# A change to a kernel

A Trainium2 kernel in raw Bass. Each change is traced through the code before it is run; then its result is given, and at the end why.

## The inputs

From the reference program:

~~~python
kernel_name = 'mk_xattn_ffn_d1_seqx_r8_a53ef8'
~~~

The reference program's inputs, by name, type and shape:

~~~text
x: float32 [16, 256, 128]
ctx_1024: float32 [16, 64, 128]
mask_BxS2_ik0: int32 [16, 64]
L0_xattn_Wq: float32 [128, 128]
L0_xattn_Wk: float32 [128, 128]
L0_xattn_Wv: float32 [128, 128]
L0_xattn_Wo: float32 [128, 128]
L0_ffn_gate_w: float32 [8, 128]
L0_ffn_wi_gate: float32 [8, 512, 128]
L0_ffn_wi_up: float32 [8, 512, 128]
L0_ffn_wo: float32 [8, 128, 512]
~~~

## The kernel

This version passes the check below. Parts that the changes do not touch are left out, as marked.

~~~python
from contextlib import ExitStack
import concourse.bass as bass
import numpy as np
from concourse import mybir
F32 = mybir.dt.float32
F32R = mybir.dt.float32r
BF16 = mybir.dt.bfloat16
I32 = mybir.dt.int32
ALU = mybir.AluOpType
ACT = mybir.ActivationFunctionType
AX = mybir.AxisListType
P = 128
B, LQ, LK, D = 16, 256, 64, 128
HEADS, DPH = 16, 8
GROUPS, HG = 4, 4
TOKENS = B * LQ
TILES = TOKENS // P
E, F, TOPK = 8, 512, 2
CAP = int(TOKENS / E * 1.25)
ESLOTS = TOPK * CAP
SLOTS = E * ESLOTS
STILES = ESLOTS // P
ROW = 132
EPS = 1e-5
BIG = float(2.0 ** 127)
SCALE = DPH ** -0.5
ONE_ROW = 96
NROW = ONE_ROW + 1 + HEADS
FT = F // P
CHUNKS = [(0, 4), (4, 3), (7, 3)]
C_IDENT = 0
C_KMASK = C_IDENT + P
C_VMASK = C_KMASK + GROUPS * HG
C_REV = C_VMASK + 2 * P
C_BASE = C_REV + E
C_TRASH = C_BASE + TOPK * E
C_TOKEN = C_TRASH + TILES * TOPK
C_TRI = C_TOKEN + TILES
NCONST = C_TRI + P
# ... lines 40 to 64 left out
def program(nc, x, ctx, mask, wq, wk, wv, wo, gate, wgu, wdn, const, empty, zeros, out):
    slots = nc.dram_tensor("slots", [SLOTS + TOPK * TOKENS, ROW], F32, kind="Internal").ap()
    back = [nc.dram_tensor(f"back{k}", [TOKENS + ESLOTS, D], F32, kind="Internal").ap() for k in range(TOPK)]
    x_t = x.rearrange("(t p) d -> p t d", p=P)
    out_t = out.rearrange("(t p) d -> p t d", p=P)
    with ExitStack() as stack:
        def sb(name, shape, dt=F32, where=stack):
            return where.enter_context(nc.sbuf_tensor(name, shape, dt))
        def sem(name):
            return stack.enter_context(nc.semaphore(name))
        X = sb("X", [P, TILES, D])
        C = sb("C", [P, NCONST])
        W_RAW = [sb(f"w_raw{v}", [P, 2 * F + FT * D]) for v in range(2)]
        W_HI = [sb(f"w_hi{v}", [P, 2 * F], F32R) for v in range(2)]
        W_LO = [sb(f"w_lo{v}", [P, 2 * F], F32R) for v in range(2)]
        XL = [sb(f"xl{v}", [P, STILES, ROW]) for v in range(2)]
        IDX = [sb(f"idx{v}", [P, STILES], I32) for v in range(2)]
        part1 = ExitStack()
        def s1(name, shape, dt=F32):
            return sb(name, shape, dt, part1)
        TRI = s1("tri", [P, P], BF16)
        ONES = s1("ones", [P, P], BF16)
        CTX = s1("ctx", [P, B, LK])
        CTXM = s1("ctxm", [P, B, LK])
        CTX_HI = s1("ctx_hi", [P, B * LK], F32R)
        CTX_LO = s1("ctx_lo", [P, B * LK], F32R)
        MASKI = s1("maski", [P, B, LK], I32)
        MASKF = s1("maskf", [P, B, LK])
        ANY = s1("any", [P, B])
        NW = D + GROUPS * 96
        WQK = s1("wqk", [P, NW])
        WQK_HI = s1("wqk_hi", [P, NW], F32R)
        WQK_LO = s1("wqk_lo", [P, NW], F32R)
        SEL_HI = s1("sel_hi", [P, GROUPS, 3, 32], F32R)
        SEL_LO = s1("sel_lo", [P, GROUPS, 3, 32], F32R)
        WV = s1("wv", [P, D])
        WO = s1("wo", [P, D])
        GATE = s1("gate", [P, E])
        KC = s1("kc", [P, B, GROUPS, LK])
        VALL = s1("vall", [P, B, D])
        STATS = s1("stats", [P, TILES, 6])
        MV = s1("mv", [P, TILES, 2])
        VE = s1("ve", [P, TILES])
        RSTD = s1("rstd", [P, TILES])
        HALF = s1("half", [P, TILES])
        XN = [s1(f"xn{v}", [P, 2, D]) for v in range(2)]
        XT_HI = [s1(f"xt_hi{v}", [P, LQ], F32R) for v in range(2)]
        XT_LO = [s1(f"xt_lo{v}", [P, LQ], F32R) for v in range(2)]
        Q_HI = s1("q_hi", [P, LQ], F32R)
        Q_LO = s1("q_lo", [P, LQ], F32R)
        QS = [s1(f"qs{v}", [P, GROUPS, LQ], F32R) for v in range(2)]
        KS = [s1(f"ks{v}", [P, GROUPS, HG * LK], F32R) for v in range(2)]
        V2 = [s1(f"v2{v}", [P, 2, GROUPS, 32]) for v in range(2)]
        MNEG = [s1(f"mneg{v}", [P, 2, 1 + HEADS]) for v in range(2)]
        PROBS = [s1(f"probs{v}", [P, GROUPS, 2, LQ]) for v in range(2)]
        LOGD = s1("logd", [P, LQ])
        GUESS = s1("guess", [P, LQ])
        ERR = s1("err", [P, LQ])
        RNEG = s1("rneg", [P, LQ])
        AT = s1("at", [P, LQ])
# ... lines 125 to 128 left out
        RALL = s1("rall", [P, TILES, ROW])
        RN = [s1(f"rn{v}", [P, 2, D]) for v in range(2)]
        X2T = [s1(f"x2t{v}", [P, LQ]) for v in range(2)]
        ROWS = [s1(f"rows{v}", [P, 2, ROW]) for v in range(2)]
        LOGIT = s1("logit", [P, 4, E])
# ... lines 134 to 137 left out
        TOP = s1("top", [P, TOPK, 4])
        CODE = s1("code", [P, TOPK, 4])
        OH = s1("oh", [P, 4, TOPK, E], BF16)
        SEEN = s1("seen", [P, TOPK * E], BF16)
        SEENF = s1("seenf", [P, TOPK * E])
        ADDED = s1("added", [P, TOPK * E])
        DELTA = s1("delta", [P, 4])
        EXPD = s1("expd", [P, 4])
        DEN = s1("den", [P, 4])
        RK = s1("rk", [P, 4, TOPK])
        SB = s1("sb", [P, 4, TOPK])
        OKAY = s1("okay", [P, 4, TOPK])
        SLOTF = s1("slotf", [P, 4, TOPK])
        SLOT = [s1(f"slot{v}", [P, 2 * TOPK], I32) for v in range(2)]
        part1.close()
        part2 = ExitStack()
        def s2(name, shape, dt=F32):
            return sb(name, shape, dt, part2)
        EX_HI = [s2(f"ex_hi{v}", [P, ESLOTS], F32R) for v in range(2)]
        EX_LO = [s2(f"ex_lo{v}", [P, ESLOTS], F32R) for v in range(2)]
        SG = [s2(f"sg{v}", [P, 512]) for v in range(2)]
        H = [s2(f"h{v}", [P, FT, 512]) for v in range(2)]
        YS = [s2(f"ys{v}", [P, 4, D]) for v in range(2)]
        part2.close()
        part3 = ExitStack()
        FB = [[sb(f"fb{k}{q}", [P, 8, D], F32, part3) for q in range(4)] for k in range(TOPK)]
        part3.close()
        BANK = [stack.enter_context(nc.psum_tensor(f"bank{i}", [P, 512], F32)) for i in range(8)]
        MX, ST, QP, DEN_PS, M0, M1 = BANK[0:2], BANK[2:4], BANK[4], BANK[5], BANK[6], BANK[7]
        OUT_PS = ST[1]
        K_PS = [MX[0], MX[1], QP, DEN_PS]
        GATE_PS, UP_PS, TB, Y_PS = BANK[0:2], BANK[2:4], BANK[4:6], BANK[6:8]
        const_in, mask_in, ctx_in, w_in = sem("const_in"), sem("mask_in"), sem("ctx_in"), sem("w_in")
# ... lines 171 to 173 left out
        raw_in = [sem(f"raw_in{v}") for v in range(2)]
# ... lines 175 to 185 left out
        mx_full, m_ready, mt_full, aug_ready = sem("mx_full"), sem("m_ready"), sem("mt_full"), sem("aug_ready")
        st_full, p_ready, den_full, pv_full = sem("st_full"), sem("p_ready"), sem("den_full"), sem("pv_full")
        logd_ready, guess_ready, newton_step = sem("logd_ready"), sem("guess_ready"), sem("newton_step")
# ... lines 189 to 194 left out
        rows_kept = sem("rows_kept")
        sent = [sem(f"sent{v}") for v in range(2)]
        xl_in = [sem(f"xl_in{v}") for v in range(2)]
        w_hi_ready, w_ready = sem("w_hi_ready"), sem("w_ready")
        tb_full, ex_hi_ready, ex_ready, idx_ready = sem("tb_full"), sem("ex_hi_ready"), sem("ex_ready"), sem("idx_ready")
        g_full, u_full = sem("g_full"), sem("u_full")
        sg_ready, h_ready, dn_full, y_ready = sem("sg_ready"), sem("h_ready"), sem("dn_full"), sem("y_ready")
        returned = [sem(f"returned{v}") for v in range(2)]
        fb_in = [sem(f"fb_in{q}") for q in range(4)]
        add_step, out_ready, stored = sem("add_step"), sem("out_ready"), sem("stored")
        IDENT = C[:, C_IDENT:C_IDENT + P]
        KMASK = C[:, C_KMASK:C_VMASK]
        VMASK = C[:, C_VMASK:C_REV].rearrange("p (s g c) -> p s g c", s=2, g=GROUPS)
        def over_batches(eng, step):
            for i in range(-1, 8):
                step(0, i)
            with eng.Fori(4, 7) as it:
                step(it, 0)
                step(it, 1)
            for i in range(14, B + 6):
                step(0, i)
        def has(it, off, ahead):
            return not isinstance(it, int) or 0 <= off + ahead < B
        def wait(eng, s, value):
            if not isinstance(value, int) or value > 0:
                eng.wait_ge(s, value)
        def held(eng, value):
            return value if isinstance(value, int) else eng.to_reg(value)
        def over_experts(eng, pair):
            pair(0, False)
            with eng.Fori(1, E // 2 - 1) as it:
                pair(it, False)
            pair(E // 2 - 1, True)
        RETURNS = [[sum(CHUNKS[m % 3][1] for m in range(n) if m % 2 == w) for w in range(2)] for n in range(7)]
        block = stack.enter_context(nc.Block())
        @block.sync
        def _(sp):
# ... lines 232 to 238 left out
            sp.dma_start(C[:], const).then_inc(const_in, 16)
            sp.dma_start(WO[:], wo).then_inc(w_in, 16)
            sp.dma_start(GATE[:], gate).then_inc(w_in, 16)
            sp.wait_ge(setup, 5)
            sp.wait_ge(pool_setup, 1)
            for g in range(GROUPS):
                sp.dma_start(KC[ONE_ROW:ONE_ROW + 1, :, g, :], MASKF[ONE_ROW:ONE_ROW + 1]).then_inc(ext_in, 16)
            for e in range(E):
                sp.dma_start(slots[e * ESLOTS:(e + 1) * ESLOTS, :], empty).then_inc(filled, 16)
            for k in range(TOPK):
                for q in range(TOKENS // 1024):
                    sp.dma_start(back[k][q * 1024:(q + 1) * 1024, :], zeros).then_inc(filled, 16)
            for v in range(2):
                sp.dma_start(W_RAW[v][:, 0:2 * F], wgu[v]).then_inc(raw_in[v], 16)
                sp.dma_start(W_RAW[v][:, 2 * F:], wdn[v]).then_inc(raw_in[v], 16)
            for v in range(2):
                sp.wait_ge(sent[v], 64 * (B // 2))
            for v in range(2):
                sp.dma_start(XL[v][:], slots[v * ESLOTS:(v + 1) * ESLOTS, :].rearrange("(t p) c -> p t c", p=P)
                             ).then_inc(xl_in[v], 16)
            def pair(it, last):
                for v in range(2):
                    if last:
                        continue
                    sp.wait_ge(y_ready, 6 * it + 3 * v + 3)
                    e = 2 * it + (v + 2)
                    sp.dma_start(W_RAW[v][:, 0:2 * F], wgu[bass.ds(e, 1)].rearrange("a p f -> (a p) f")).then_inc(raw_in[v], 16)
                    sp.dma_start(W_RAW[v][:, 2 * F:], wdn[bass.ds(e, 1)].rearrange("a p f -> (a p) f")).then_inc(raw_in[v], 16)
                    sp.dma_start(XL[v][:], slots[bass.ds(e * ESLOTS, ESLOTS), :].rearrange("(t p) c -> p t c", p=P)
                                 ).then_inc(xl_in[v], 16)
            over_experts(sp, pair)
            for v in range(2):
                sp.wait_ge(returned[v], 16 * 10 * (E // 2))
            for q in range(4):
                for k in range(TOPK):
                    sp.dma_start(FB[k][q][:], back[k][q * 1024:(q + 1) * 1024, :].rearrange("(t p) d -> p t d", p=P)
                                 ).then_inc(fb_in[q], 16)
            for q in range(4):
                sp.wait_ge(out_ready, q + 1)
                sp.dma_start(out_t[:, 8 * q:8 * q + 8, :], X[:, 8 * q:8 * q + 8, :]).then_inc(stored, 16)
            sp.wait_ge(stored, 64)
        @block.gpsimd
        def _(pool):
# ... lines 282 to 301 left out
            nc.gpsimd.tensor_copy(TRI[:], C[:, C_TRI:C_TRI + P])
            nc.gpsimd.tensor_copy(RALL[:, :, D + 2], C[:, C_TOKEN:C_TOKEN + TILES]).then_inc(pool_setup, 1)
            def inverse_deviation(part, tiles):
                pool.wait_ge(ve_ready, part)
                nc.gpsimd.tensor_tensor(RSTD[:, tiles], VE[:, tiles], HALF[:, tiles], ALU.pow).then_inc(rstd_ready, 1)
# ... lines 307 to 311 left out
            def spread_keys(it, off, c):
                i = 2 * it + (off + c)
                v = (off + c) % 2
                wait(pool, st_full, 4 * i - 4)
                nc.gpsimd.tensor_tensor(
                    KS[v][0:NROW].rearrange("p g (h k) -> p g h k", h=HG),
                    KC[0:NROW, bass.ds(i, 1)].rearrange("p a g k -> p (a g) k").unsqueeze(2).to_broadcast([NROW, GROUPS, HG, LK]),
                    KMASK[0:NROW].rearrange("p (g h) -> p g h", g=GROUPS).unsqueeze(3).to_broadcast([NROW, GROUPS, HG, LK]),
                    ALU.mult).then_inc(ks_ready, 1)
            def spread_values(it, off):
                i = 2 * it + off
                wait(pool, pv_full, i - 1)
                nc.gpsimd.tensor_tensor(
                    V2[off % 2][:].rearrange("p s g c -> p s (g c)"),
                    VALL[:, bass.ds(i, 1), :].to_broadcast([P, 2, D]),
                    VMASK.rearrange("p s g c -> p s (g c)"), ALU.mult).then_inc(v2_ready, 1)
            def inverse_deviation2(it, off):
                i, u = 2 * it + off, off % 2
                wait(pool, ve2_ready, i - 1)
                nc.gpsimd.tensor_tensor(RSTD2[u][:], VE2[u][:], HALF[:, 0:2], ALU.pow).then_inc(rstd2_ready, 1)
            def send(it, off, t):
                u = off % 2
                for k in range(TOPK):
                    nc.gpsimd.indirect_dma_start(
                        out=slots[:, :], out_offset=bass.IndirectOffsetOnAxis(ap=SLOT[u][:, TOPK * t + k:TOPK * t + k + 1], axis=0),
                        in_=ROWS[u][:, t, :], in_offset=None).then_inc(sent[u], 16)
            def step(it, off):
                i, u = 2 * it + off, off % 2
                late = isinstance(it, int) and off > B
                if has(it, off, -2) and not late:
                    inverse_deviation2(it, off)
                if has(it, off, -6):
                    ready = held(pool, i - 5)
                    pool.wait_ge(filled, 16 * (E + TOPK * TOKENS // 1024))
                    pool.wait_ge(slot_ready, ready)
                    pool.wait_ge(rows_ready, ready)
                    send(it, off, 0)
                if has(it, off, -2) and late:
                    inverse_deviation2(it, off)
                if has(it, off, 1):
                    spread_keys(it, off, 1)
                if isinstance(it, int) and off == -1:
                    inverse_deviation(2, slice(8, TILES))
                if has(it, off, 0):
                    spread_values(it, off)
                if has(it, off, -6):
                    send(it, off, 1)
            over_batches(pool, step)
            def split_weights(e, v, loads):
                loaded, used = held(pool, 32 * loads), held(pool, 12 * e - 12)
                pool.wait_ge(const_in, 16)
                pool.wait_ge(raw_in[v], loaded)
                wait(pool, u_full, used)
                nc.gpsimd.tensor_copy(W_HI[v][:], W_RAW[v][:, 0:2 * F]).then_inc(w_hi_ready, 1)
                pool.wait_ge(w_hi_ready, e + 1)
                nc.gpsimd.tensor_tensor(W_LO[v][:], W_RAW[v][:, 0:2 * F], W_HI[v][:].bitcast(F32), ALU.subtract
                                        ).then_inc(w_ready, 1)
# ... lines 369 to 387 left out
        def _(act):
            nc.scalar.preload_act_table_set("natural_log_exp_and_others")
            for q in range(4):
                act.dma_start(X[:, 8 * q:8 * q + 8, :], x_t[:, 8 * q:8 * q + 8, :]).then_inc(x_in[q], 16)
            act.wait_ge(wqk_in, 32)
            nc.scalar.copy(WQK_HI[:], WQK[:]).then_inc(wsplit, 1)
            act.wait_ge(setup, 3)
            nc.scalar.copy(CTX_HI[:], CTXM[:].rearrange("p b k -> p (b k)")).then_inc(ctx_split, 1)
            for n in range(8):
                g, half = n // 2, n % 2
                act.wait_ge(k_full, n + 1)
                nc.scalar.copy(KC[0:96, 8 * half:8 * half + 8, g, :].bitcast(F32R),
                               K_PS[n % 4][0:96, :].rearrange("p (b k) -> p b k", k=LK)).then_inc(k_hi, 1)
            for n in range(4):
                act.wait_ge(v_full, n + 1)
                nc.scalar.copy(VALL[:, 4 * n:4 * n + 4, :], ST[n % 2][:].rearrange("p (b d) -> p b d", d=D)).then_inc(v_used, 1)
            def exps(it, off, c, j):
                i = 2 * it + (off + c)
                act.wait_ge(st_full, 4 * i + (j + 1))
                if j == 0:
                    wait(act, pv_full, i - 1)
                nc.scalar.activation(PROBS[(off + c) % 2][:, j].rearrange("p s q -> p (s q)"), ST[j % 2][:], ACT.Exp
                                     ).then_inc(p_ready, 1)
            def stack_queries(it, off, h):
                i, u = 2 * it + off, off % 2
                act.wait_ge(sel_full, 2 * i + (3 + h))
                if h == 0:
                    wait(act, st_full, 4 * i)
                nc.scalar.copy(QS[1 - u][0:96, 2 * h:2 * h + 2, :].rearrange("p g q -> p (g q)"), QP[0:96, :]).then_inc(qs_ready, 1)
            def step(it, off):
                i, u = 2 * it + off, off % 2
                if isinstance(it, int) and off in (B, B + 1):
                    act.wait_ge(raw_in[off - B], 32)
                    nc.scalar.copy(W_HI[off - B][:], W_RAW[off - B][:, 0:2 * F]).then_inc(w_hi_ready, 1)
                if u == 1 and has(it, off, -5):
                    act.wait_ge(delta_ready, it + ((off - 5) // 2 + 1))
                    nc.scalar.activation(EXPD[:], DELTA[:], ACT.Exp).then_inc(expd_ready, 1)
                if has(it, off, 1):
                    act.wait_ge(tx_full, i + 2)
                    wait(act, q_full, i)
                    nc.scalar.copy(XT_HI[1 - u][:], M0[:, 0:LQ]).then_inc(xth_ready, 1)
                if has(it, off, -1):
                    exps(it, off, -1, 2)
                if has(it, off, -6):
                    act.wait_ge(slot_ready, i - 5)
                    act.wait_ge(rows_kept, i - 5)
                    wait(act, sent[u], 64 * it + 64 * ((off - 6) // 2))
                    nc.scalar.copy(ROWS[u][:], RALL[:, bass.ds(2 * i - 12, 2), :]).then_inc(rows_ready, 1)
                if has(it, off, -1):
                    exps(it, off, -1, 3)
                if has(it, off, 1):
                    act.wait_ge(q_full, i + 2)
                    nc.scalar.mul(Q_HI[:], M0[:, 0:LQ], SCALE).then_inc(qhi_ready, 1)
                if has(it, off, -2):
                    act.wait_ge(tx2_full, i - 1)
                    nc.scalar.copy(X2T[u][:], M1[:, 0:LQ]).then_inc(x2t_ready, 1)
                    nc.scalar.copy(RALL[:, bass.ds(2 * i - 4, 2), 0:D], RN[u][:]).then_inc(rows_kept, 1)
                if has(it, off, -1):
                    act.wait_ge(den_full, i)
                    nc.scalar.activation(LOGD[:], DEN_PS[:, 0:LQ], ACT.Ln).then_inc(logd_ready, 1)
                if has(it, off, -1):
                    act.wait_ge(logd_ready, i)
                    nc.scalar.activation(GUESS[:], LOGD[:], ACT.Exp, scale=-1.0).then_inc(guess_ready, 1)
                if has(it, off, 1):
                    stack_queries(it, off, 0)
                if has(it, off, 0):
                    act.wait_ge(mt_full, i + 1)
                    nc.scalar.copy(QS[u][ONE_ROW:NROW, :, :],
                                   M0[0:1 + HEADS, 0:LQ].unsqueeze(1).to_broadcast([1 + HEADS, GROUPS, LQ])).then_inc(aug_ready, 1)
                if has(it, off, 1):
                    stack_queries(it, off, 1)
                if has(it, off, 0):
                    exps(it, off, 0, 0)
                    exps(it, off, 0, 1)
            over_batches(act, step)
            def slots_hi(tn, v):
                for c, (t0, nt) in enumerate(CHUNKS):
                    act.wait_ge(tb_full, tn + (c + 1))
                    nc.scalar.copy(EX_HI[v][:, t0 * P:(t0 + nt) * P], TB[(3 * v + c) % 2][:, 0:nt * P]).then_inc(ex_hi_ready, 1)
            slots_hi(0, 0)
            def pair(it, last):
                for v in range(2):
                    for c, (t0, nt) in enumerate(CHUNKS):
                        for f in range(FT):
                            m = 12 * v + 4 * c + f
                            act.wait_ge(g_full, 24 * it + (m + 1))
                            wait(act, h_ready, 24 * it + (m - 1))
                            nc.scalar.activation(SG[m % 2][:, 0:nt * P], GATE_PS[m % 2][:, 0:nt * P], ACT.Silu).then_inc(sg_ready, 1)
                    if not (last and v == 1):
                        slots_hi(6 * it + (3 * v + 3), 1 - v)
            over_experts(act, pair)
        @block.tensor
        def _(pe):
            def product3(ps, hi, lo, m_hi, m_lo):
                nc.tensor.matmul(ps, hi, m_hi, start=True, stop=False)
                nc.tensor.matmul(ps, lo, m_hi, start=False, stop=False)
                return nc.tensor.matmul(ps, hi, m_lo, start=False, stop=True)
# ... lines 485 to 505 left out
            def row_scores(it, off, m):
                i, u = 2 * it + off, off % 2
                t, b = m // 2, m % 2
                if m == 0:
                    pe.wait_ge(qs_ready, 2 * i + 2)
                    pe.wait_ge(ks_ready, i + 1)
                wait(pe, m_ready, 4 * i + (m - 1))
                for gg in range(2):
                    g = 2 * b + gg
                    mm = nc.tensor.matmul(MX[b][:, gg * HG * LK:(gg + 1) * HG * LK],
                                          QS[u][0:ONE_ROW + 1, g, t * P:(t + 1) * P], KS[u][0:ONE_ROW + 1, g, :],
                                          start=True, stop=True)
                mm.then_inc(mx_full, 1)
            def scores(it, off, c, j):
                i, u = 2 * it + (off + c), (off + c) % 2
                if j == 0:
                    pe.wait_ge(aug_ready, i + 1)
                wait(pe, p_ready, 4 * i + (j - 1))
                for s in range(2):
                    mm = nc.tensor.matmul(ST[j % 2][:, s * LQ:(s + 1) * LQ], KS[u][0:NROW, j, s * P:(s + 1) * P],
                                          QS[u][0:NROW, j, :], start=True, stop=True)
                mm.then_inc(st_full, 1)
            def select(it, off, h):
                i = 2 * it + off
                if h == 0:
                    pe.wait_ge(qlo_ready, i + 2)
                wait(pe, qs_ready, 2 * i + (2 + h))
                if h == 0 and off % 2 == 1 and has(it, off, -5):
                    pe.wait_ge(rk_used, it + ((off - 5) // 2 + 1))
                for gg in range(2):
                    g = 2 * h + gg
                    ps = QP[0:96, gg * LQ:(gg + 1) * LQ]
                    nc.tensor.matmul(ps, SEL_HI[:, g].rearrange("p a c -> p (a c)"), Q_HI[:], start=True, stop=False)
                    mm = nc.tensor.matmul(ps, SEL_LO[:, g].rearrange("p a c -> p (a c)"), Q_LO[:], start=False, stop=True)
                mm.then_inc(sel_full, 1)
            def values(it, off, what):
                v = (off + 1) % 2
                for s in range(2):
                    for g in range(GROUPS):
                        w = V2[v][:, s, g, :] if what == 0 else VMASK[:, s, g, :]
                        mm = nc.tensor.matmul((OUT_PS, DEN_PS)[what][32 * g:32 * g + 32, 0:LQ], w,
                                              PROBS[v][:, g, s, :], start=(s == 0), stop=(s == 1))
                return mm
            def step(it, off):
                i, u = 2 * it + off, off % 2
                if has(it, off, 1):
                    pe.wait_ge(xn_ready, i + 2)
                    wait(pe, qlo_ready, i + 1)
                    for t in range(2):
                        mm = nc.tensor.transpose(M0[:, t * P:(t + 1) * P], XN[1 - u][:, t, :], IDENT)
                    mm.then_inc(tx_full, 1)
                if has(it, off, 0):
                    row_scores(it, off, 0)
# ... lines 559 to 570 left out
                    nc.tensor.matmul(ranks, ONES[:], SEEN[:].unsqueeze(1).to_broadcast([P, 4, n]),
                                     start=False, stop=True, skip_group_check=True).then_inc(rk_full, 1)
                if has(it, off, -1):
                    scores(it, off, -1, 3)
                if has(it, off, 0):
                    row_scores(it, off, 1)
                if has(it, off, 1):
                    pe.wait_ge(xtl_ready, i + 2)
                    product3(M0[:, 0:LQ], WQK_HI[:, 0:D], WQK_LO[:, 0:D], XT_HI[1 - u][:], XT_LO[1 - u][:]).then_inc(q_full, 1)
                if has(it, off, 0):
                    row_scores(it, off, 2)
                if has(it, off, -1):
                    pe.wait_ge(p_ready, 4 * i)
                    wait(pe, at_ready, i - 1)
                    values(it, off, 1).then_inc(den_full, 1)
                if has(it, off, 0):
                    row_scores(it, off, 3)
                if has(it, off, -2):
                    pe.wait_ge(rn_ready, i - 1)
                    pe.wait_ge(x1_ready, i - 1)
                    for t in range(2):
                        mm = nc.tensor.transpose(M1[:, t * P:(t + 1) * P], RN[u][:, t, :], IDENT)
                    mm.then_inc(tx2_full, 1)
                if has(it, off, 1):
                    select(it, off, 0)
                if has(it, off, -1):
                    pe.wait_ge(v2_ready, i)
                    values(it, off, 0).then_inc(pv_full, 1)
                if has(it, off, -2):
                    pe.wait_ge(x2t_ready, i - 1)
                    for t in range(2):
                        mm = nc.tensor.matmul(M1[:, t * E:(t + 1) * E], X2T[u][:, t * P:(t + 1) * P], GATE[:], start=True, stop=True)
                    mm.then_inc(lg_full, 1)
                if has(it, off, 0):
                    pe.wait_ge(m_ready, 4 * i + 4)
                    for t in range(2):
                        mm = nc.tensor.transpose(M0[0:1 + HEADS, t * P:(t + 1) * P], MNEG[u][:, t, :], IDENT)
                    mm.then_inc(mt_full, 1)
                if has(it, off, 1):
                    select(it, off, 1)
                if has(it, off, -1):
                    pe.wait_ge(at_ready, i)
                    if has(it, off, -2):
                        pe.wait_ge(logit_ready, i - 1)
                    for t in range(2):
                        mm = nc.tensor.matmul(M1[:, t * D:(t + 1) * D], AT[:, t * P:(t + 1) * P], WO[:], start=True, stop=True)
                    mm.then_inc(wo_full, 1)
                if has(it, off, 0):
                    scores(it, off, 0, 0)
                    scores(it, off, 0, 1)
            over_batches(pe, step)
            def turn_slots(tn, loads, v, chunks):
                pe.wait_ge(xl_in[v], 16 * loads)
                for c in chunks:
                    t0, nt = CHUNKS[c]
                    wait(pe, ex_ready, tn + (c - 1))
                    for t in range(nt):
                        mm = nc.tensor.transpose(TB[(3 * v + c) % 2][:, t * P:(t + 1) * P], XL[v][:, t0 + t, 0:D], IDENT)
                    mm.then_inc(tb_full, 1)
            def down(it, n, v, nt):
                pe.wait_ge(h_ready, 24 * it + 4 * (n + 1))
                if n >= 2 or not isinstance(it, int):
                    wait(pe, y_ready, 6 * it + (n - 1))
                for t in range(nt):
                    for f in range(FT):
                        mm = nc.tensor.matmul(Y_PS[n % 2][:, t * D:(t + 1) * D], H[n % 2][:, f, t * P:(t + 1) * P],
                                              W_RAW[v][:, 2 * F + f * D:2 * F + (f + 1) * D], start=(f == 0), stop=(f == FT - 1))
                mm.then_inc(dn_full, 1)
# ... lines 639 to 662 left out
        def _(dve):
# ... lines 664 to 679 left out
            def statistics(first, last):
                for t in range(first, last):
                    if t % 8 == 0:
                        dve.wait_ge(x_in[t // 8], 16)
                    ins = nc.vector.bn_stats(STATS[:, t, :], X[:, t, :])
                return ins
            def mean_and_variance(first, last, steps):
                dve.wait_ge(setup, steps)
                for t in range(first, last):
                    ins = nc.vector.bn_aggr(MV[:, t, :], STATS[:, t, :])
                ins.then_inc(setup, 1)
                dve.wait_ge(setup, steps + 1)
                nc.vector.tensor_scalar(VE[:, first:last], MV[:, first:last, 1], EPS, None, ALU.add).then_inc(ve_ready, 1)
# ... lines 693 to 704 left out
            def norm(i, v):
                if not isinstance(i, int) or i >= 4:
                    dve.wait_ge(rstd_ready, 2)
                wait(dve, tx_full, i - 1)
                for t in range(2):
                    tile = 2 * i + t
                    ins = nc.vector.tensor_scalar(
                        XN[v][:, t, :], X[:, bass.ds(tile, 1), :].rearrange("p a d -> p (a d)"),
                        MV[:, bass.ds(tile, 1), 0], RSTD[:, bass.ds(tile, 1)], ALU.subtract, ALU.mult)
                ins.then_inc(xn_ready, 1)
            dve.wait_ge(rstd_ready, 1)
            norm(0, 0)
            ROUTE = 20
            def row_max(it, off, m):
                i, u = 2 * it + off, off % 2
                t, b = m // 2, m % 2
                dve.wait_ge(mx_full, 4 * i + (m + 1))
                if m == 0:
                    wait(dve, mt_full, i - 1)
                nc.vector.tensor_reduce(MNEG[u][:, t, 1 + 8 * b:9 + 8 * b], MX[b][:].rearrange("p (h k) -> p h k", k=LK),
                                        AX.X, ALU.max, negate=True).then_inc(m_ready, 1)
            def link(r, step):
                dve.wait_ge(route_step, ROUTE * r + step)
# ... lines 728 to 761 left out
            def place(r, part):
                oh = OH[:].rearrange("p t k e -> p t (k e)")
                base = C[:, C_BASE:C_TRASH].unsqueeze(1).to_broadcast([P, 4, TOPK * E])
                spare = C[:, bass.ds(8 * r + C_TRASH, 4 * TOPK)].rearrange("p (t k) -> p t k", k=TOPK)
                first = RALL[:, bass.ds(4 * r, 4), D]
                second = RALL[:, bass.ds(4 * r, 4), D + 1]
                if part == 0:
                    dve.wait_ge(expd_ready, r + 1)
                    nc.vector.tensor_scalar(DEN[:], EXPD[:], 1.0, None, ALU.add).then_inc(route_step, 1)
                    dve.wait_ge(oh_ready, r + 1)
                    nc.vector.tensor_tensor(R2[:], oh, base, ALU.mult).then_inc(route_step, 1)
                elif part == 1:
                    link(r, 12)
                    nc.vector.reciprocal(first, DEN[:]).then_inc(route_step, 1)
                    nc.vector.tensor_reduce(SB[:], R2[:].rearrange("p t (k e) -> p t k e", k=TOPK), AX.X, ALU.add).then_inc(route_step, 1)
                elif part == 2:
                    link(r, 13)
                    nc.vector.tensor_tensor(second, EXPD[:], first, ALU.mult)
                    nc.vector.tensor_reduce(ADDED[:], OH[:].rearrange("p t k e -> p (k e) t"), AX.X, ALU.add).then_inc(route_step, 1)
                elif part == 3:
                    link(r, 15)
                    nc.vector.tensor_tensor(SEENF[:], SEENF[:], ADDED[:], ALU.add).then_inc(route_step, 1)
                elif part == 4:
                    dve.wait_ge(rk_full, r + 1)
                    nc.vector.tensor_tensor(R3[:], QP[:, 0:4 * TOPK * E].rearrange("p (t n) -> p t n", t=4), oh, ALU.mult).then_inc(rk_used, 1)
                elif part == 5:
                    dve.wait_ge(rk_used, r + 1)
                    nc.vector.tensor_reduce(RK[:], R3[:].rearrange("p t (k e) -> p t k e", k=TOPK), AX.X, ALU.add).then_inc(route_step, 1)
                    link(r, 16)
                    nc.vector.tensor_copy(SEEN[:], SEENF[:])
                elif part == 6:
                    link(r, 17)
                    nc.vector.tensor_scalar(OKAY[:], RK[:], float(CAP), None, ALU.is_lt)
                    nc.vector.tensor_tensor(SLOTF[:], SB[:], RK[:], ALU.add).then_inc(route_step, 1)
                elif part == 7:
                    link(r, 18)
                    nc.vector.tensor_tensor(SLOTF[:], SLOTF[:], spare, ALU.subtract).then_inc(route_step, 1)
                elif part == 8:
                    link(r, 19)
                    nc.vector.tensor_tensor(SLOTF[:], SLOTF[:], OKAY[:], ALU.mult).then_inc(route_step, 1)
            def routing(it, off, part):
                if off % 2 == 0 and has(it, off, -4):
                    choose(it + (off - 4) // 2, part)
                elif off % 2 == 1 and has(it, off, -5):
                    place(it + (off - 5) // 2, part)
            def step(it, off):
                i, u = 2 * it + off, off % 2
                if isinstance(it, int) and off in (B, B + 1):
                    dve.wait_ge(w_hi_ready, off - B + 1)
                    nc.vector.tensor_tensor(W_LO[off - B][:], W_RAW[off - B][:, 0:2 * F], W_HI[off - B][:].bitcast(F32), ALU.subtract
                                            ).then_inc(w_ready, 1)
                if has(it, off, 0):
                    row_max(it, off, 0)
                routing(it, off, 0)
                if has(it, off, -2):
                    there = held(dve, 2 * i - 3)
                    dve.wait_ge(x_in[3], 16)
                    dve.wait_ge(ln2_step, there)
                    for t in range(2):
                        ins = nc.vector.bn_aggr(MV2[u][:, t, :], STATS2[u][:, t, :])
                    ins.then_inc(ln2_step, 1)
                if has(it, off, 1):
                    dve.wait_ge(xth_ready, i + 2)
                    nc.vector.tensor_tensor(XT_LO[1 - u][:], M0[:, 0:LQ], XT_HI[1 - u][:].bitcast(F32), ALU.subtract).then_inc(xtl_ready, 1)
                if has(it, off, -2):
                    dve.wait_ge(ln2_step, 2 * i - 2)
                    nc.vector.tensor_scalar(VE2[u][:], MV2[u][:, :, 1], EPS, None, ALU.add).then_inc(ve2_ready, 1)
                routing(it, off, 1)
                if has(it, off, 0):
                    row_max(it, off, 1)
                routing(it, off, 2)
                if has(it, off, 1):
                    dve.wait_ge(qhi_ready, i + 2)
                    wait(dve, sel_full, 2 * i + 2)
                    nc.vector.scalar_tensor_tensor(out=Q_LO[:], in0=M0[:, 0:LQ], scalar=SCALE, in1=Q_HI[:].bitcast(F32),
                                                   op0=ALU.mult, op1=ALU.subtract).then_inc(qlo_ready, 1)
                routing(it, off, 3)
                if has(it, off, 0):
                    row_max(it, off, 2)
                if has(it, off, -2):
                    dve.wait_ge(rstd2_ready, i - 1)
                    wait(dve, rows_kept, i - 3)
                    for t in range(2):
                        ins = nc.vector.tensor_scalar(
                            RN[u][:, t, :], X[:, bass.ds(2 * i + (t - 4), 1), :].rearrange("p a d -> p (a d)"),
                            MV2[u][:, t, 0:1], RSTD2[u][:, t:t + 1], ALU.subtract, ALU.mult)
                    ins.then_inc(rn_ready, 1)
                routing(it, off, 4)
                if has(it, off, 2):
                    norm(2 * it + (off + 2), u)
                routing(it, off, 5)
                if has(it, off, 0):
                    row_max(it, off, 3)
                routing(it, off, 6)
                if has(it, off, -1):
                    dve.wait_ge(guess_ready, i)
                    nc.vector.tensor_tensor(ERR[:], DEN_PS[:, 0:LQ], GUESS[:], ALU.mult).then_inc(newton_step, 1)
                routing(it, off, 7)
                if has(it, off, -1):
# ... lines 861 to 896 left out
            def slots_lo(tn, v):
                for c, (t0, nt) in enumerate(CHUNKS):
                    cols = slice(t0 * P, (t0 + nt) * P)
                    dve.wait_ge(ex_hi_ready, tn + (c + 1))
                    nc.vector.tensor_tensor(EX_LO[v][:, cols], TB[(3 * v + c) % 2][:, 0:nt * P], EX_HI[v][:, cols].bitcast(F32),
                                            ALU.subtract).then_inc(ex_ready, 1)
            def tokens_of(v, loads):
                dve.wait_ge(xl_in[v], 16 * loads)
                nc.vector.tensor_copy(IDX[v][:], XL[v][:, :, D + 2]).then_inc(idx_ready, 1)
            def weigh(it, n, v):
                t0, nt = CHUNKS[n % 3]
                dve.wait_ge(dn_full, 6 * it + (n + 1))
                wait(dve, returned[n % 2], 160 * it + 16 * RETURNS[n][n % 2])
                for t in range(nt):
                    k = (t0 + t) * P // CAP
                    ins = nc.vector.tensor_scalar(YS[n % 2][:, t, :], Y_PS[n % 2][:, t * D:(t + 1) * D],
                                                  XL[v][:, t0 + t, D + k:D + k + 1], None, ALU.mult)
                ins.then_inc(y_ready, 1)
            slots_lo(0, 0)
            tokens_of(0, 1)
            def pair(it, last):
                for v in range(2):
# ... lines 919 to 933 left out
                    if not (last and v == 1):
                        for w in range(2):
                            wait(dve, returned[w], 160 * it + 16 * RETURNS[3 * v][w])
                        tokens_of(1 - v, it + (v + 1))
            over_experts(dve, pair)
            for q in range(4):
                dve.wait_ge(fb_in[q], 32)
                xv = X[:, 8 * q:8 * q + 8, :]
                nc.vector.tensor_tensor(FB[0][q][:], FB[0][q][:], FB[1][q][:], ALU.add).then_inc(add_step, 1)
                dve.wait_ge(add_step, q + 1)
                nc.vector.tensor_tensor(xv, xv, FB[0][q][:], ALU.add).then_inc(out_ready, 1)
def kernel(**inputs):
    import concourse.bacc as bacc
    from concourse.bass_utils import run_bass_kernel_spmd
    a = {k: np.asarray(v) for k, v in inputs.items()}
    const, empty, zeros = constants()
    def stacked(w):
        g = w.reshape(D, GROUPS, 1, 32)
        return np.ascontiguousarray(np.broadcast_to(g, (D, GROUPS, 3, 32)).reshape(D, GROUPS * 96))
    wg, wu, wd = (a["L0_ffn_" + n] for n in ("wi_gate", "wi_up", "wo"))
    arrays = {
        "x": np.ascontiguousarray(a["x"].reshape(TOKENS, D)),
        "ctx": np.ascontiguousarray(a["ctx_1024"].transpose(2, 0, 1)),
        "mask": np.ascontiguousarray(a["mask_BxS2_ik0"]),
        "wq": a["L0_xattn_Wq"],
        "wk": stacked(a["L0_xattn_Wk"]),
        "wv": a["L0_xattn_Wv"],
        "wo": a["L0_xattn_Wo"],
        "gate": np.ascontiguousarray(a["L0_ffn_gate_w"].T),
        "wgu": np.ascontiguousarray(np.concatenate([wg.transpose(0, 2, 1), wu.transpose(0, 2, 1)], axis=2)),
        "wdn": np.ascontiguousarray(wd.transpose(0, 2, 1).reshape(E, FT, P, D).transpose(0, 2, 1, 3).reshape(E, P, FT * D)),
        "const": const,
        "empty": empty,
        "zeros": zeros,
    }
    nc = bacc.Bacc("TRN2", target_bir_lowering=False, num_devices=1)
    args = [nc.dram_tensor(f"in_{n}", v.shape, mybir.dt.from_np(v.dtype), kind="ExternalInput").ap() for n, v in arrays.items()]
    args.append(nc.dram_tensor("out", (TOKENS, D), F32, kind="ExternalOutput").ap())
    program(nc, *args)
    r = run_bass_kernel_spmd(nc, [{f"in_{n}": v for n, v in arrays.items()}], core_ids=[0])
    return r.results[0]["out"].reshape(B, LQ, D)
~~~

## The check

Each version is built for the chip and then run in the instruction-level simulator with its race detector on. The run must end, and the outputs must be finite and agree with the reference within bounds. A version can fail by a data race, a semaphore race, a deadlock, NaN or inf, wrong values, a read of memory that it has not written, or a refusal by the build. The simulator fills memory that was never written with NaN and refuses most reads of bytes that still belong to an earlier tile. The race detector takes semaphore waits and drains, with what follows from them, as order. Queue order serves between TensorE's matmuls and transposes, except in the row-tile case below; on another engine it does not order a compute instruction's write after an earlier compute instruction's read, whatever the distance. It also counts as data races, when nothing orders them, two engines on one PSUM bank and 32-partition quadrant, reads included; two matmuls from different row tiles of one tiling mode into one bank and quadrant; and two Pool instructions in which different Q7 cores both read or both write the same 16 partitions, the cores being counted from each operand's start partition. A wait on an engine's compute instruction covers its earlier compute instructions. Most reads of SBUF or PSUM bytes last written under another tensor's name are refused, padding included.

## Change 1, to the kernel above

~~~diff
--- before.py
+++ after.py
@@ -158,10 +158,8 @@
         SG = [s2(f"sg{v}", [P, 512]) for v in range(2)]
         H = [s2(f"h{v}", [P, FT, 512]) for v in range(2)]
         YS = [s2(f"ys{v}", [P, 4, D]) for v in range(2)]
+        FB = [[s2(f"fb{k}{q}", [P, 8, D]) for q in range(4)] for k in range(TOPK)]
         part2.close()
-        part3 = ExitStack()
-        FB = [[sb(f"fb{k}{q}", [P, 8, D], F32, part3) for q in range(4)] for k in range(TOPK)]
-        part3.close()
         BANK = [stack.enter_context(nc.psum_tensor(f"bank{i}", [P, 512], F32)) for i in range(8)]
         MX, ST, QP, DEN_PS, M0, M1 = BANK[0:2], BANK[2:4], BANK[4], BANK[5], BANK[6], BANK[7]
         OUT_PS = ST[1]
@@ -200,7 +198,7 @@
         g_full, u_full = sem("g_full"), sem("u_full")
         sg_ready, h_ready, dn_full, y_ready = sem("sg_ready"), sem("h_ready"), sem("dn_full"), sem("y_ready")
         returned = [sem(f"returned{v}") for v in range(2)]
-        fb_in = [sem(f"fb_in{q}") for q in range(4)]
+        fb_in = [[sem(f"fb_in{k}{q}") for q in range(4)] for k in range(TOPK)]
         add_step, out_ready, stored = sem("add_step"), sem("out_ready"), sem("stored")
         IDENT = C[:, C_IDENT:C_IDENT + P]
         KMASK = C[:, C_KMASK:C_VMASK]
@@ -267,12 +265,15 @@
                     sp.dma_start(XL[v][:], slots[bass.ds(e * ESLOTS, ESLOTS), :].rearrange("(t p) c -> p t c", p=P)
                                  ).then_inc(xl_in[v], 16)
             over_experts(sp, pair)
-            for v in range(2):
-                sp.wait_ge(returned[v], 16 * 10 * (E // 2))
-            for q in range(4):
-                for k in range(TOPK):
+            for k in range(TOPK):
+                for v in range(2):
+                    left = 16 * 10 * (E // 2)
+                    if k == 0 and v == 1:
+                        left -= 16 * CHUNKS[2][1]
+                    sp.wait_ge(returned[v], left)
+                for q in range(4):
                     sp.dma_start(FB[k][q][:], back[k][q * 1024:(q + 1) * 1024, :].rearrange("(t p) d -> p t d", p=P)
-                                 ).then_inc(fb_in[q], 16)
+                                 ).then_inc(fb_in[k][q], 16)
             for q in range(4):
                 sp.wait_ge(out_ready, q + 1)
                 sp.dma_start(out_t[:, 8 * q:8 * q + 8, :], X[:, 8 * q:8 * q + 8, :]).then_inc(stored, 16)
@@ -416,9 +417,9 @@
                 nc.scalar.copy(QS[1 - u][0:96, 2 * h:2 * h + 2, :].rearrange("p g q -> p (g q)"), QP[0:96, :]).then_inc(qs_ready, 1)
             def step(it, off):
                 i, u = 2 * it + off, off % 2
-                if isinstance(it, int) and off in (B, B + 1):
-                    act.wait_ge(raw_in[off - B], 32)
-                    nc.scalar.copy(W_HI[off - B][:], W_RAW[off - B][:, 0:2 * F]).then_inc(w_hi_ready, 1)
+                if isinstance(it, int) and off in (B + 4, B + 5):
+                    act.wait_ge(raw_in[off - B - 4], 32)
+                    nc.scalar.copy(W_HI[off - B - 4][:], W_RAW[off - B - 4][:, 0:2 * F]).then_inc(w_hi_ready, 1)
                 if u == 1 and has(it, off, -5):
                     act.wait_ge(delta_ready, it + ((off - 5) // 2 + 1))
                     nc.scalar.activation(EXPD[:], DELTA[:], ACT.Exp).then_inc(expd_ready, 1)
@@ -438,16 +439,17 @@
                 if has(it, off, 1):
                     act.wait_ge(q_full, i + 2)
                     nc.scalar.mul(Q_HI[:], M0[:, 0:LQ], SCALE).then_inc(qhi_ready, 1)
+                if has(it, off, -1):
+                    act.wait_ge(den_full, i)
+                    nc.scalar.activation(LOGD[:], DEN_PS[:, 0:LQ], ACT.Ln).then_inc(logd_ready, 1)
                 if has(it, off, -2):
                     act.wait_ge(tx2_full, i - 1)
                     nc.scalar.copy(X2T[u][:], M1[:, 0:LQ]).then_inc(x2t_ready, 1)
-                    nc.scalar.copy(RALL[:, bass.ds(2 * i - 4, 2), 0:D], RN[u][:]).then_inc(rows_kept, 1)
-                if has(it, off, -1):
-                    act.wait_ge(den_full, i)
-                    nc.scalar.activation(LOGD[:], DEN_PS[:, 0:LQ], ACT.Ln).then_inc(logd_ready, 1)
                 if has(it, off, -1):
                     act.wait_ge(logd_ready, i)
                     nc.scalar.activation(GUESS[:], LOGD[:], ACT.Exp, scale=-1.0).then_inc(guess_ready, 1)
+                if has(it, off, -2):
+                    nc.scalar.copy(RALL[:, bass.ds(2 * i - 4, 2), 0:D], RN[u][:]).then_inc(rows_kept, 1)
                 if has(it, off, 1):
                     stack_queries(it, off, 0)
                 if has(it, off, 0):
@@ -574,11 +576,11 @@
                     scores(it, off, -1, 3)
                 if has(it, off, 0):
                     row_scores(it, off, 1)
+                if has(it, off, 0):
+                    row_scores(it, off, 2)
                 if has(it, off, 1):
                     pe.wait_ge(xtl_ready, i + 2)
                     product3(M0[:, 0:LQ], WQK_HI[:, 0:D], WQK_LO[:, 0:D], XT_HI[1 - u][:], XT_LO[1 - u][:]).then_inc(q_full, 1)
-                if has(it, off, 0):
-                    row_scores(it, off, 2)
                 if has(it, off, -1):
                     pe.wait_ge(p_ready, 4 * i)
                     wait(pe, at_ready, i - 1)
@@ -596,16 +598,16 @@
                 if has(it, off, -1):
                     pe.wait_ge(v2_ready, i)
                     values(it, off, 0).then_inc(pv_full, 1)
+                if has(it, off, 0):
+                    pe.wait_ge(m_ready, 4 * i + 4)
+                    for t in range(2):
+                        mm = nc.tensor.transpose(M0[0:1 + HEADS, t * P:(t + 1) * P], MNEG[u][:, t, :], IDENT)
+                    mm.then_inc(mt_full, 1)
                 if has(it, off, -2):
                     pe.wait_ge(x2t_ready, i - 1)
                     for t in range(2):
                         mm = nc.tensor.matmul(M1[:, t * E:(t + 1) * E], X2T[u][:, t * P:(t + 1) * P], GATE[:], start=True, stop=True)
                     mm.then_inc(lg_full, 1)
-                if has(it, off, 0):
-                    pe.wait_ge(m_ready, 4 * i + 4)
-                    for t in range(2):
-                        mm = nc.tensor.transpose(M0[0:1 + HEADS, t * P:(t + 1) * P], MNEG[u][:, t, :], IDENT)
-                    mm.then_inc(mt_full, 1)
                 if has(it, off, 1):
                     select(it, off, 1)
                 if has(it, off, -1):
@@ -806,13 +808,12 @@
                     place(it + (off - 5) // 2, part)
             def step(it, off):
                 i, u = 2 * it + off, off % 2
-                if isinstance(it, int) and off in (B, B + 1):
-                    dve.wait_ge(w_hi_ready, off - B + 1)
-                    nc.vector.tensor_tensor(W_LO[off - B][:], W_RAW[off - B][:, 0:2 * F], W_HI[off - B][:].bitcast(F32), ALU.subtract
+                if isinstance(it, int) and off in (B + 4, B + 5):
+                    dve.wait_ge(w_hi_ready, off - B - 3)
+                    nc.vector.tensor_tensor(W_LO[off - B - 4][:], W_RAW[off - B - 4][:, 0:2 * F], W_HI[off - B - 4][:].bitcast(F32), ALU.subtract
                                             ).then_inc(w_ready, 1)
                 if has(it, off, 0):
                     row_max(it, off, 0)
-                routing(it, off, 0)
                 if has(it, off, -2):
                     there = held(dve, 2 * i - 3)
                     dve.wait_ge(x_in[3], 16)
@@ -823,6 +824,7 @@
                 if has(it, off, 1):
                     dve.wait_ge(xth_ready, i + 2)
                     nc.vector.tensor_tensor(XT_LO[1 - u][:], M0[:, 0:LQ], XT_HI[1 - u][:].bitcast(F32), ALU.subtract).then_inc(xtl_ready, 1)
+                routing(it, off, 0)
                 if has(it, off, -2):
                     dve.wait_ge(ln2_step, 2 * i - 2)
                     nc.vector.tensor_scalar(VE2[u][:], MV2[u][:, :, 1], EPS, None, ALU.add).then_inc(ve2_ready, 1)
@@ -836,8 +838,6 @@
                     nc.vector.scalar_tensor_tensor(out=Q_LO[:], in0=M0[:, 0:LQ], scalar=SCALE, in1=Q_HI[:].bitcast(F32),
                                                    op0=ALU.mult, op1=ALU.subtract).then_inc(qlo_ready, 1)
                 routing(it, off, 3)
-                if has(it, off, 0):
-                    row_max(it, off, 2)
                 if has(it, off, -2):
                     dve.wait_ge(rstd2_ready, i - 1)
                     wait(dve, rows_kept, i - 3)
@@ -846,6 +846,8 @@
                             RN[u][:, t, :], X[:, bass.ds(2 * i + (t - 4), 1), :].rearrange("p a d -> p (a d)"),
                             MV2[u][:, t, 0:1], RSTD2[u][:, t:t + 1], ALU.subtract, ALU.mult)
                     ins.then_inc(rn_ready, 1)
+                if has(it, off, 0):
+                    row_max(it, off, 2)
                 routing(it, off, 4)
                 if has(it, off, 2):
                     norm(2 * it + (off + 2), u)
@@ -937,11 +939,14 @@
                         tokens_of(1 - v, it + (v + 1))
             over_experts(dve, pair)
             for q in range(4):
-                dve.wait_ge(fb_in[q], 32)
+                dve.wait_ge(fb_in[0][q], 16)
                 xv = X[:, 8 * q:8 * q + 8, :]
-                nc.vector.tensor_tensor(FB[0][q][:], FB[0][q][:], FB[1][q][:], ALU.add).then_inc(add_step, 1)
+                nc.vector.tensor_tensor(xv, xv, FB[0][q][:], ALU.add).then_inc(add_step, 1)
+            for q in range(4):
+                dve.wait_ge(fb_in[1][q], 16)
                 dve.wait_ge(add_step, q + 1)
-                nc.vector.tensor_tensor(xv, xv, FB[0][q][:], ALU.add).then_inc(out_ready, 1)
+                xv = X[:, 8 * q:8 * q + 8, :]
+                nc.vector.tensor_tensor(xv, xv, FB[1][q][:], ALU.add).then_inc(out_ready, 1)
 def kernel(**inputs):
     import concourse.bacc as bacc
     from concourse.bass_utils import run_bass_kernel_spmd
~~~

### Trace

1. The hunks in order.
 - FB moves from its own `part3` overlay into `part2`, after YS.
 - `fb_in` grows from 4 to 8 semaphores, indexed `[k][q]`.
 - SP: loads of `back[0]` start when returned[0] is full and returned[1] lacks `16 * CHUNKS[2][1]`; loads of `back[1]` follow the full counts.
 - ACT: the first two W_HI copies move from off 16, 17 to 20, 21. The `Ln` goes ahead of the X2T copy, and the RALL copy goes behind GUESS.
 - PE: `row_scores(2)` precedes product3 (MX[0], M0). The MNEG transposes (M0) precede the gate matmuls (M1).
 - DVE: W_LO goes to off 20, 21; `routing(…, 0)` goes behind XT_LO; `row_max(2)` goes behind RN.
 - DVE tail: X += FB[0] for all q, then X += FB[1].

2. Space. CAP = 640 and ESLOTS = 1280. The old part2 holds EX_HI 10240, EX_LO 10240, SG 4096, H 16384, YS 4096: 45056 bytes per partition. FB adds 8 × 4096 = 32768, making 77824. Part1, which shares the base, holds CTX through MASKF 24576, KC 16384, VALL 8192, QS 8192, KS 8192, PROBS 16384, RALL 16896 and more, past 98000. The peak therefore stays at part1.

3. Do FB's new bytes collide with live data? FB now covers offsets 45056 to 77824. Summing part1 in order puts KC at 35424 to 51808, then VALL, STATS, MV, VE, RSTD, HALF, XN, XT, Q_HI, Q_LO and QS up to 77792, then 32 bytes of KS. All of these belong to attention. SP loads after `returned` counts from experts 6 and 7. Those scatters carry YS, which follows `y_ready` (DVE), `dn_full` (PE) and `sg_ready` (ACT), each issued after its engine's attention work. Pool's reads of KC and VALL are followed by `ks_ready` and `v2_ready`, which PE waits on. FB no longer shares a byte with EX, SG, H or YS, so an early load cannot strike the last expert. Every FB byte is written by its DMA under FB's name before DVE reads it.

4. Is 592 enough for `back[0]`? Per pair, chunks n = 0..5 have sizes 4,3,3,4,3,3. Parity 0 gets 4+3+3 = 10 and parity 1 gets 3+4+3 = 10, so the full count is 16·10·4 = 640 each. The first pass waits 640 on returned[0] and 640−48 = 592 on returned[1]. The omitted scatters are n = 5, tiles 7, 8, 9. `k = (t0 + t) * P // CAP` gives 896//640 = 1, 1024//640 = 1, 1152//640 = 1, so all three belong to k = 1. The mixed chunk n = 4 (tiles 4 to 6, tile 4 being k = 0) is parity 0 and is waited for in full.

5. Could n = 5's completions stand in for an earlier parity-1 scatter at 592? The Trainium skill's DMA page warns of exactly that when DMAs in flight share a semaphore. Before writing YS[1] for n = 5, `weigh` executes `wait(dve, returned[n % 2], 160 * it + 16 * RETURNS[n][n % 2])`. With it = 3 and RETURNS[5][1] = 3+4 = 7, that is 480+112 = 592. The last three scatters need that chunk's YS, so none is issued before all 592 have arrived. The scatter lines themselves are left out; the counts agree with the printed waits. No substitution is possible.

6. The second pass waits 640 on both and reads `back[1]`. The zero fills precede everything through Pool's `filled` wait. Each `fb_in[k][q]` receives one 16, matched by DVE's wait for 16. SP needs nothing from DVE between its two groups of loads, so the tail has no cycle.

7. Final sums. Loop one writes X for q = 0..3 and raises add_step to 4. In loop two, `dve.wait_ge(add_step, q + 1)` covers the in-place read after write. Earlier DVE reads of X lie behind `y_ready`, the scatters, SP and `fb_in`. `out_ready` is raised only by the second sum, so the stores see both terms. The change of association is rounding only.

8. W_HI and W_LO at off 20, 21. `over_batches` ends at `range(14, B + 6)`, i.e. 21, so both trips run. Indices are `off - B - 4` = 0, 1; DVE waits `off - B - 3` = 1, 2. ACT waits raw_in 32, whose loads SP issues before its `sent` waits. ACT step 20 copies W_HI before it waits slot_ready 15; of ACT step 20, DVE step 20 needs only that copy. At 21 ACT may need DVE step 20, already past w_hi_ready 1. That order is acyclic. Pool's e = 2 split waits u_full 12, which comes out of the expert phase behind ACT's SG work, so it cannot supply w_hi_ready's first two. PE's w_ready wait and Pool's call site are left out.

9. ACT's new order. PE raises den_full before tx2_full, so waiting for den_full first makes no cycle. Does the new `Ln` overwrite LOGD while the previous GUESS still reads it? GUESS leads to guess_ready, DVE and at_ready, and PE's `wait(pe, at_ready, i - 1)` precedes den_full i; closed. GUESS keeps its logd_ready wait. The RALL copy has no wait of its own, but the tx2_full wait stands earlier in ACT's stream under the same condition, and PE passed rn_ready before it. rows_kept still rises once per step; DVE's `rows_kept, i - 3` asks for step i−2, e.g. 5 at i = 8.

10. `row_scores(2)` waits m_ready 4i+1, which row_max 0 gives. At i = 0 that is 1, at i = 7 it is 29, at i = 15 it is 61. It writes MX[0], whose reader is that row_max. DVE's row_max 0 needs only mx_full 4i+1 and mt_full i−1, both already issued, so PE reaches product3. M0 is still guarded by xtl_ready.

11. MNEG transposes earlier. They wait m_ready 4i+4. In DVE, row_max 3 comes after RN, row_max 2, place's rk_full, norm's tx_full i+1 and routing 5. The PE side of those (row_scores 0–3, ranks, tx) precedes the transposes. The gate matmuls, now later, feed logit work that DVE reaches after row_max 3 as far as printed; choose is partly unseen, but it handles batches off−4 and off−3, whose logits were made in earlier steps. M0's last readers are ACT's Q_HI and DVE's Q_LO; Q_LO waits qhi_ready and precedes row_max 3. The next M0 write follows scores(0, 0)'s aug_ready wait. M1 is untouched by the move.

12. DVE's moves. Place part 0 still precedes part 1, with `link(r, 12)` between. XT_LO needs xth_ready; ACT's earlier new-step waits are delta_ready, from the previous step's choose, and the XT_HI copy's own tx_full and q_full. RN before row_max 2 needs rstd2_ready from Pool, which rests on ve2_ready, raised earlier in the same DVE step. In the late case, off = 17, Pool first wants slot_ready 12 and rows_ready 12; ACT's ROWS copy at step 17 asks rows_kept 12, raised by step 13. RN's write over PE's and ACT's old reads is covered by rows_kept i−3, itself behind tx2_full. MNEG reuse remains covered by row_max 0's mt_full.

13. Weighing. The riskiest new access is the early read of `back[0]` during the last chunk. It closes on `weigh`'s wait for 592 and on tiles 7 to 9 being k = 1. No fault appears in printed code; the remaining doubt lies in the left-out choose, scatter and PE lines. The forecast is a pass.

Verdict before the run: it passes the check (chance of passing: 89 in 100).

### Result

The version passed the check.

## Why change 1 passed

A near version failed with a data race:

~~~text
RaceCondition: Single-core race (core 0)
WRITE(fb02) without proper synchronization with prior op READ(ex_hi1) which is PE instruction #1907, but this WRITE is only synchronized with PE instructions through #1902. The current op is SDMA packets on HWDGE queue of SP (qSPDynamicHW) engines 0,1,2,3,4,5,6,7,8,9,10,11,12,13,14,15 (#54 on engine 0).
Prior Instruction I-3767 :  PE Matmult out=[dt.float32@bank3_set:[[512, 128], [1, 384]]] in=[dt.float32r@ex_hi1_set+896:[[1280, 128], [1, 384]], dt.float32r@w_lo1_set+896:[[1024, 128], [1, 128]]] start_tensor_calc=False stop_tensor_calc=False tile_size=(128, 128) tile_position=(0, 0) 
[cut]
~~~

From that version to this one:

~~~diff
--- before.py
+++ after.py
@@ -159,8 +159,6 @@
         H = [s2(f"h{v}", [P, FT, 512]) for v in range(2)]
         YS = [s2(f"ys{v}", [P, 4, D]) for v in range(2)]
+        FB = [[s2(f"fb{k}{q}", [P, 8, D]) for q in range(4)] for k in range(TOPK)]
         part2.close()
-        part3 = ExitStack()
-        FB = [[sb(f"fb{k}{q}", [P, 8, D], F32, part3) for q in range(4)] for k in range(TOPK)]
-        part3.close()
         BANK = [stack.enter_context(nc.psum_tensor(f"bank{i}", [P, 512], F32)) for i in range(8)]
         MX, ST, QP, DEN_PS, M0, M1 = BANK[0:2], BANK[2:4], BANK[4], BANK[5], BANK[6], BANK[7]
~~~

The delicate place is the early load of `back[0]`. SP waits for 640 on returned[0] but only 592 on returned[1], so the last chunk's three scatters, and the matmuls feeding them, may still be open. What keeps this right is `FB = [[s2(...` standing before `part2.close()`: FB then lies at 45056 to 77824, behind YS, and shares no byte with EX, SG, H or YS.

The near version has the same waits but lays FB from the base of the overlay. There fb02 covers 8192 to 12288 and EX_HI[1] covers 5120 to 10240. The message names `WRITE(fb02)` by SP's DMA against a PE matmul reading `ex_hi1_set+896`, 384 columns: chunk `(7, 3)`, bytes 8704 to 10240, inside fb02. SP was ordered after PE only through #1902; the read is #1907. That rule is the check's: the order must follow from semaphore waits or drains.

The version before change 1 also overlaid EX with FB, but waited for 640 on both semaphores, so the last scatters, and the matmuls before them, were done.

The DRAM side holds too: tiles 7 to 9 give `k` = 1, and `weigh` waits for 592 before rewriting YS[1].

The trace in hindsight. The forecast was right. Step 3 decided it: "FB no longer shares a byte with EX, SG, H or YS" is the near version's fault, closed. Steps 4 and 5 closed the DRAM side with 592 and the three k = 1 tiles. Step 13 ranked that DRAM read as riskiest, while the near run broke on the SBUF overlay. No conclusion in it fails, but step 6 says too much with "SP needs nothing from DVE between its two groups of loads": the second wait for 640 on returned[1] needs the last chunk's scatters, which follow DVE's last `weigh`. There is still no cycle, because that `weigh` comes before DVE's first `fb_in` wait. The scatter lines, `choose`, PE's w_ready wait and Pool's `split_weights` call were left out, so steps 4, 5, 8 and 11 rest partly on unseen code; the pass settles those doubts for the simulator, not for a chip.

To carry over. When a load is allowed to start before the last chunk has drained, check by byte ranges whether its destination overlays buffers that chunk still reads, as well as whether its source is complete.
